# Vector-engine schedule of the per-hop edge scan: interleaving the batch stages and thinning the waits between dependent Vector instructions

A Trainium2 kernel in raw Bass, reviewed for correctness before it was run.

## The reference

~~~python
import numpy as np
import jax
import jax.numpy as jnp
def _softmax(x, axis=-1):
    return jax.nn.softmax(x, axis=axis)
def _gelu(x):
    return jax.nn.gelu(x, approximate=True)
def _silu(x):
    return jax.nn.silu(x)
def _sigmoid(x):
    return jax.nn.sigmoid(x)
def _layernorm(x, axis=-1, eps=1e-05):
    m = jnp.mean(x, axis=axis, keepdims=True)
    v = jnp.var(x, axis=axis, keepdims=True)
    return (x - m) / jnp.sqrt(v + eps)
def _scatter_add(tgt, idx, src, axis=0):
    return tgt.at[idx].add(src)
def _segment_sum(src, seg, n):
    return jax.ops.segment_sum(src, seg, n)
kernel_name = 'mk_gnn_resnorm_d1_gnn_r8_b59937'
def setup_inputs(seed: int=0):
    np.random.seed(seed)
    _w = jnp.asarray
    def _rec_inputs():
        import jax
        import jax.numpy as jnp
        _gk = jax.random.key(seed)
        x = 3.989e-05 + 0.1 * jax.random.normal(jax.random.fold_in(_gk, 1), (12500, 64), jnp.float32)
        _s = jax.random.randint(jax.random.fold_in(_gk, 2), (100000,), 0, 12500, jnp.int32)
        _d = jax.random.randint(jax.random.fold_in(_gk, 3), (100000,), 0, 12500, jnp.int32)
        _loop = jnp.arange(12500, dtype=jnp.int32)
        src = jnp.concatenate([_s, _d, _loop])
        dst = jnp.concatenate([_d, _s, _loop])
        _o = jnp.argsort(dst, stable=True)
        src = src[_o]
        dst = dst[_o]
        edge_type_64 = jax.random.randint(jax.random.fold_in(_gk, 12), (212500,), 0, 64, jnp.int32)
        return (x, src, dst, edge_type_64)
    x, src, dst, edge_type_64 = _rec_inputs()
    def _L0_gnn_setup():
        import jax, jax.numpy as jnp
        import numpy as np
        N_HOPS = 2
        NEG_SLOPE = 0.2
        def _hop(emb, head, tail, rel_e, W, N):
            a_input = jnp.concatenate([emb[head], emb[tail]], axis=-1)
            e = jnp.sum(a_input @ W * rel_e, axis=-1)
            e = jax.nn.leaky_relu(e, NEG_SLOPE)
            seg_max = jax.ops.segment_max(e, head, num_segments=N)
            ex = jnp.exp(e - seg_max[head])
            denom = jax.ops.segment_sum(ex, head, num_segments=N)
            alpha = ex / denom[head]
            agg = jax.ops.segment_sum(emb[tail] * alpha[:, None], head, num_segments=N)
            return agg + emb
        key = jax.random.key(seed)
        k1, k2, k3, k4, k5 = jax.random.split(key, 5)
        N, E, D, R = (12500, 200000, 64, 64)
        edge_index = jax.random.randint(k1, (2, E), 0, N, dtype=jnp.int64)
        edge_type = jax.random.randint(k2, (E,), 0, R, dtype=jnp.int64)
        entity_emb = jax.random.normal(k3, (N, D), dtype=jnp.float32) * 0.1
        relation_emb = jax.random.normal(k4, (R, D), dtype=jnp.float32) * 0.1
        W = jax.random.normal(k5, (2 * D, D), dtype=jnp.float32) * 0.1
        return {'edge_index': edge_index, 'edge_type': edge_type, 'entity_emb': entity_emb, 'relation_emb': relation_emb, 'W': W}
    _L0_gnn_all = _L0_gnn_setup()
    _L0_gnn_in = {k: v for k, v in _L0_gnn_all.items() if k in ('relation_emb', 'W')}
    del _L0_gnn_all
    return {'x': x, 'src': src, 'dst': dst, 'edge_type_64': edge_type_64, 'L0_gnn_relation_emb': _L0_gnn_in['relation_emb'], 'L0_gnn_W': _L0_gnn_in['W']}
def reference(x, src, dst, edge_type_64, L0_gnn_relation_emb, L0_gnn_W):
    import jax
    import jax.numpy as jnp
    def _L0_gnn_ref(edge_index, edge_type, entity_emb, relation_emb, W):
        import jax, jax.numpy as jnp
        import numpy as np
        N_HOPS = 2
        NEG_SLOPE = 0.2
        def _hop(emb, head, tail, rel_e, W, N):
            a_input = jnp.concatenate([emb[head], emb[tail]], axis=-1)
            e = jnp.sum(a_input @ W * rel_e, axis=-1)
            e = jax.nn.leaky_relu(e, NEG_SLOPE)
            seg_max = jax.ops.segment_max(e, head, num_segments=N)
            ex = jnp.exp(e - seg_max[head])
            denom = jax.ops.segment_sum(ex, head, num_segments=N)
            alpha = ex / denom[head]
            agg = jax.ops.segment_sum(emb[tail] * alpha[:, None], head, num_segments=N)
            return agg + emb
        head, tail = (edge_index[0], edge_index[1])
        N = entity_emb.shape[0]
        rel_e = relation_emb[edge_type]
        res = entity_emb
        emb = entity_emb
        for _ in range(N_HOPS):
            emb = _hop(emb, head, tail, rel_e, W, N)
            norm = jnp.maximum(jnp.linalg.norm(emb, axis=-1, keepdims=True), 1e-12)
            emb = emb / norm
            res = 0.5 * res + emb
        return res
    edge_index = jnp.stack([src, dst])
    x = _layernorm(x + _L0_gnn_ref(edge_index, edge_type_64, x, L0_gnn_relation_emb, L0_gnn_W), axis=-1)
    return x
_drawn_inputs = setup_inputs
def setup_inputs(seed=0):
    import zlib
    import numpy as np
    out = dict(_drawn_inputs(seed))
    spreads = {}
    factors = {'L0_gnn_relation_emb': 4.163, 'L0_gnn_W': 4.238}
    for name, (base, spread) in spreads.items():
        noise = np.random.default_rng([zlib.crc32(name.encode()), seed]).standard_normal(out[name].shape)
        drawn = base * np.exp(spread * noise) if base else spread * noise
        out[name] = jnp.asarray(drawn.astype(out[name].dtype))
    for name, factor in factors.items():
        out[name] = (out[name] * factor).astype(out[name].dtype)
    return out
~~~

## The kernel before

This version passed the check below.

Parts that the change does not touch are left out, as marked.

~~~python
import concourse.bass as bass
from concourse import mybir
from contextlib import ExitStack
def gnn_kernel(nc, x, src, dst, etype, rel, W, out):
    f32, i32, bf16 = mybir.dt.float32, mybir.dt.int32, mybir.dt.bfloat16
    ALU, ACT, AX = mybir.AluOpType, mybir.ActivationFunctionType, mybir.AxisListType
    L = 128
    N, D = x.shape
    E = src.shape[0]
    T = rel.shape[0]
    HOPS = 2
    NB = -(-(N + 1) // L)
    NP = NB * L
    COLS = -(-E // (L * 64)) * 64
    EP = L * COLS
    KB = COLS // L
    NL = N - (NB - 1) * L
    NEG = -1.0e30
    FAR = float(1 << 22)
    V = D + 1
    S = V + 1
    RW = D + T + 3
    TAIL, TYPE, HEAD = D + T, D + T + 1, D + T + 2
    rec = nc.dram_tensor("rec_sorted", [EP + 1, RW], f32, kind="Internal").ap()
    x_head = nc.dram_tensor("head_rows", [EP, T], f32, kind="Internal").ap()
    tq = nc.dram_tensor("tail_rows", [NP, D + T], f32, kind="Internal").ap()
    pt = nc.dram_tensor("p_rows", [NP, T], f32, kind="Internal").ap()
    states = nc.dram_tensor("edge_states", [EP, S], f32, kind="Internal").ap()
    ctx = ExitStack()
    with ctx:
        def sem(name):
            return ctx.enter_context(nc.semaphore(name))
        def sb(scope, name, shape, dt=f32):
            return scope.enter_context(nc.sbuf_tensor(name, shape, dt))
        def pb(scope, name, shape, dt=f32):
            return scope.enter_context(nc.psum_tensor(name, shape, dt))
        def reached(step, k):
            return not isinstance(step, int) or step >= k
        class Chain:
            def __init__(self, eng, s, start=0, turn=None):
                self.eng, self.sem, self.n, self.base, self.turn = eng, s, start, 0, turn
            def __call__(self, ins):
                ins.then_inc(self.sem, 1)
                self.n += 1
                self.eng.wait_ge(self.sem, self.base + self.n)
                if self.turn is not None:
                    self.eng.sem_inc(self.turn, 1)
        def rounds(eng, chain, n, links, body, peel=1):
            for i in range(peel):
                body(i)
            before = chain.n
            with eng.Fori(peel, n) as i:
                chain.base = (i - peel) * links
                body(i)
                assert chain.n == before + links, chain.n - before
            chain.n, chain.base = before + (n - peel) * links, 0
        ident = sb(ctx, "ident", [L, L])
        identb = sb(ctx, "identb", [L, L], bf16)
        pcol = sb(ctx, "pcol", [L, 1])
        iotap = sb(ctx, "iotap", [L, T, 2], bf16)
        trif = sb(ctx, "trif", [L, L])
        trib = sb(ctx, "trib", [L, L], bf16)
        onesf = sb(ctx, "onesf", [L, L])
        pbase = sb(ctx, "pbase", [L, 1])
        base = sb(ctx, "base", [L, NB])
        cnt = sb(ctx, "cnt", [L, NB])
        startix = sb(ctx, "startix", [L, NB], i32)
        endix = sb(ctx, "endix", [L, NB], i32)
        has = sb(ctx, "has", [L, NB])
        emb = sb(ctx, "emb", [L, NB, D])
        wqp = sb(ctx, "wqp", [D, 2 * T])
        psc_sem, pcar, hf_ok, six_ok = sem("p_scattered"), sem("p_carried"), sem("hf_ok"), sem("six_ok")
        pcarry = sb(ctx, "pcarry", [L, T])
        tail_state = sb(ctx, "tail_state", [L, S])
        tmp3 = sb(ctx, "tmp3", [L, NB])
        tails = sb(ctx, "tails", [L, COLS], i32)
        types = sb(ctx, "types", [L, COLS], bf16)
        keep = sb(ctx, "keep", [L, COLS])
        neg = sb(ctx, "neg", [L, COLS])
        fixix = sb(ctx, "fixix", [L, 1], i32)
        hfirst = sb(ctx, "hfirst", [L, 1], i32)
        cutT = sb(ctx, "cutT", [S, L])
        res = sb(ctx, "res", [L, NB, D])
        dve_links, act_links, pe_links, pool_links = (sem(n) for n in ("dve_links", "act_links", "pe_links", "pool_links"))
        turns, pe_turns, sp_turns = sem("pool_turns"), sem("pe_turns"), sem("sp_turns")
        chain_at = {"dve": 0, "act": 0, "pool": 0}
        def one_hot(table, digits, width, q, r):
            return nc.vector.tensor_tensor(
                table[:, r, :, :, :], iota2[:, 0:width, :].unsqueeze(1).to_broadcast([L, 2, width, 2]),
                digits[:, bass.ds(4 * q, 4)].rearrange("p (a c) -> p a c", c=2).unsqueeze(2).to_broadcast([L, 2, width, 2]),
                ALU.is_equal)
        tables = ExitStack()
        ps = sb(tables, "ps0", [L, NB, T])
# ... lines 94 to 102 left out
        HR = Q4 // 8
# ... lines 104 to 108 left out
        ZR = COLS // 16
        x_zero = sem("x_zero")
        tqw, node_T, node_e, node_m, node_q = (sem(n) for n in ("tqw", "node_T", "node_e", "node_m", "node_q"))
        hloads, loads, const, wqp_ok = (sem(n) for n in ("hloads", "loads", "const", "wqp_ok"))
        with ExitStack() as s0:
            raw = sb(s0, "raw", [L, 3, KB, L], i32)
# ... lines 115 to 118 left out
            headi, digit = tails, res[:, :, :].rearrange("p b d -> p (b d)")[:, 0:COLS].bitcast(i32)
            t0b, uf = keep[:, 0:Q4], neg
            psA = [pb(s0, f"psA{k}", [L, 4 * L]) for k in range(4)]
            psw = pb(s0, "psw", [L, 4 * L])
            pads, rawf_ok, tr_ok, ev_ok, w_tr, w_ev, win_tr, win_ev, lim_ok, lim_tr = (sem(n) for n in (
                "pads", "rawf_ok", "tr_ok", "ev_ok", "w_tr", "w_ev", "win_tr", "win_ev", "lim_ok", "lim_tr"))
            GT = KB // 4 + 1
            full = (KB - 1) * L * L
            rows, rest = divmod(E - full, L)
            NPARTS = 2 + (rest > 0)
            n_loads = 2 * NPARTS + 6
            WC = COLS // 4
# ... lines 131 to 150 left out
            def _(gp):
# ... lines 152 to 157 left out
                gp.wait_ge(pads, 6)
                nc.gpsimd.affine_select(out=ident[:, :], in_=onesf[:, :], pattern=[[-1, L]], compare_op=ALU.is_equal,
                                        fill=0.0, base=0, channel_multiplier=1).then_inc(const, 1)
                nc.gpsimd.affine_select(out=trif[:, :], in_=onesf[:, :], pattern=[[1, L]], compare_op=ALU.is_gt,
                                        fill=0.0, base=0, channel_multiplier=-1).then_inc(const, 1)
                nc.gpsimd.iota(iota2[:, :, :], pattern=[[1, L], [0, 2]], base=0, channel_multiplier=0,
                               allow_small_or_imprecise_dtypes=True).then_inc(const, 1)
                nc.gpsimd.iota(iotap[:, :, :], pattern=[[1, T], [0, 2]], base=0, channel_multiplier=0,
                               allow_small_or_imprecise_dtypes=True).then_inc(const, 1)
                nc.gpsimd.iota(pbase[:, :], pattern=[[0, 1]], base=0, channel_multiplier=COLS,
                               allow_small_or_imprecise_dtypes=True).then_inc(const, 1)
                nc.gpsimd.iota(pcol[:, :], pattern=[[0, 1]], base=0, channel_multiplier=1,
                               allow_small_or_imprecise_dtypes=True).then_inc(const, 1)
            @block.tensor
# ... lines 172 to 207 left out
            def _(dve):
# ... lines 209 to 233 left out
                link(nc.vector.tensor_scalar(lim[:, 3:4], lim[:, 1:2], float(L), None, ALU.is_lt))
                nc.vector.tensor_tensor(lim[:, 4:5], lim[:, 2:3], lim[:, 3:4], ALU.mult).then_inc(lim_ok, 1)
                dve.wait_ge(lim_tr, 1)
                link(nc.vector.tensor_scalar(lim[:, 5:6], psw[:, 0:1], L - 0.5, None, ALU.is_ge))
# ... lines 238 to 242 left out
        with ExitStack() as s1:
# ... lines 244 to 256 left out
            def _(sp):
                sp.wait_ge(z_ok, 1)
                with sp.Fori(0, ZR) as i:
                    sp.dma_start(xz[:, bass.ds(i * 16 * T, 16 * T)], zeros[:, :]).then_inc(x_zero, 16)
                sp.dma_start(tq[:, 0:D].rearrange("(b p) d -> p b d", p=L), emb[:, :, :]).then_inc(tqw, 16)
                sp.wait_ge(node_q, NB // 2)
# ... lines 263 to 294 left out
            def _(act):
                with act.Fori(1, NB // 2 + 1) as i:
                    b = 2 * i - 2
                    nc.scalar.copy(stage[:, :, :], emb[:, bass.ds(b, 2), :]).then_inc(stg_ok, 1)
                    act.wait_ge(node_T, i)
                    nc.scalar.copy(eT[:, :, :], psE[:, 0:2, :]).then_inc(node_e, 1)
                    act.wait_ge(node_m, i)
                    nc.scalar.copy(qs[:, bass.ds(b, 2), :], psQ[:, 0:2, 0:T])
                    nc.scalar.copy(ps[:, bass.ds(b, 2), :], psQ[:, 0:2, T:2 * T]).then_inc(node_q, 1)
            @block.vector
            def _(dve):
# ... lines 306 to 324 left out
        with ExitStack() as s3:
            scratch = res[:, :, :].rearrange("p b d -> p (b d)")
            RB = 16 * L
# ... lines 328 to 349 left out
            OUT = 8 * 16
            RR = Q4 // 8
            block = s3.enter_context(nc.Block())
            @block.sync
            def _(sp):
                def windows(i):
                    for u in range(8):
# ... lines 357 to 360 left out
                        t0 = sp.value_load(t0i[0:1, bass.ds(q, 1)], min_val=0, max_val=NP - L)
                        sp.dma_start(win[:, u % 4, 0, :], tq[bass.ds(t0, L), :]).then_inc(win_ok[u % 4], 16)
                fits = sp.alloc_register("fits_sp")
                sp.reg_load(fits, flag[0:1, 0:1])
# ... lines 365 to 418 left out
            def _(dve):
                link = Chain(dve, dve_links, chain_at["dve"])
                def counts(q, u):
# ... lines 422 to 424 left out
                    nc.vector.tensor_tensor(ring_r[:, u % 4, :, :], psH[:, :, 0:NB],
                                            ring_r[:, (u - 1) % 4, 3:4, :].to_broadcast([L, 4, NB]), ALU.add).then_inc(r_ok, 1)
                def priors(q, u):
                    dve.wait_ge(same_ok, q + 1)
                    nc.vector.scalar_tensor_tensor(prior[:, u % 2, :, :], psS[:, :, :], 2.0,
                                                   trib[:, :].unsqueeze(1).to_broadcast([L, 4, L]),
                                                   ALU.is_equal, ALU.mult).then_inc(s_ok, 1)
                def ranks(q, u, i):
                    g, k = (u // 2) % 4, u % 2
# ... lines 434 to 439 left out
                    link(nc.vector.tensor_tensor(masked[:, :, :].rearrange("p (a c) v -> p a c v", c=2),
                                                 psG[:, :, 0:NB].rearrange("p (a c) v -> p a c v", c=2),
                                                 pairb[:, u % 4, :, :, :].rearrange("p a v c -> p a c v"), ALU.mult))
                    nc.vector.tensor_reduce(rank[:, :], masked[:, :, :], AX.X, ALU.add).then_inc(m_ok, 1)
                    dve.wait_ge(m_ok, q + 1)
                    last = nc.vector.tensor_copy(rankix[:, g, 4 * k:4 * k + 4], rank[:, :])
                    if k == 1:
                        last.then_inc(grp_ok, 1)
                def body(i):
                    for u in range(8):
                        q = 8 * i + u
                        if u % 4 == 0:
                            if reached(q, 8):
                                dve.wait_ge(rmm_ok, q - 4)
                                dve.sem_inc(dve_turns, 1)
                            nc.vector.tensor_copy(tix[:, u // 4, :], recc[:, 0, bass.ds(4 * q, 16)]).then_inc(tix_ok, 1)
                        one_hot(pairl, hl, L, q, u % 4)
                        one_hot(pairb, hb, NB, q, u % 4)
# ... lines 458 to 473 left out
            def _(pe):
# ... lines 475 to 500 left out
                def rows_of(q, u, n, fit):
                    pe.wait_ge(win_ok[u % 4], (16 if fit else 64) * n)
                    if reached(q, 2):
                        pe.wait_ge(row_out, q - 1)
# ... lines 505 to 606 left out
        J = 16
        B = COLS // J
        BR = B // 4
# ... lines 610 to 622 left out
        NG = 7
        NS = NB // NG
        for hop in range(HOPS):
            with ExitStack() as s6:
                ix = sb(s6, f"ix{hop}", [L, 4, J], i32)
                sorted_rows = hop == 0
                G = sb(s6, f"G{hop}", [L, 4, J, RW if sorted_rows else D + T])
                Xb = sb(s6, f"Xb{hop}", [L, 2, J, T])
                Pin = sb(s6, f"Pin{hop}", [L, 2, T, J + 1])
                KE = sb(s6, f"KE{hop}", [L, 2, T, J + 1])
                Pex = sb(s6, f"Pex{hop}", [L, 2, T, J + 1])
                U = sb(s6, f"U{hop}", [L, 2, J, T])
# ... lines 635 to 641 left out
                WR = sb(s6, f"WR{hop}", [L, V, J + 1])
                AE = sb(s6, f"AE{hop}", [L, 2, V, J + 1])
                ST = sb(s6, f"ST{hop}", [L, 2, V, J + 1])
                OR = sb(s6, f"OR{hop}", [L, 2, J, S])
# ... lines 646 to 657 left out
                def _(sp):
                    def load(b, u, i):
                        if reached(b, 2):
                            sp.wait_ge(pin_ok, hb0 + b - 1)
                            sp.sem_inc(sp_turns, 1)
                        sp.dma_start(Xb[:, u % 2, :, :], xv[:, bass.ds(b * J, J), :]).then_inc(xl[u % 2], 16)
                    def store(b, u, i):
                        sp.wait_ge(or_ok, hb0 + b + 1)
                        sp.sem_inc(sp_turns, 1)
                        sp.dma_start(sv[:, bass.ds(b * J, J), :], OR[:, u % 2, :, :]).then_inc(so[u % 2], 16)
                    def records(b, u):
                        if reached(b, 4):
                            sp.wait_ge(gfree, hb0 + b - 3)
                            sp.sem_inc(sp_turns, 1)
                        sp.dma_start(G[:, u % 4, :, :], rv[:, bass.ds(b * J, J), :]).then_inc(recl[u % 4], 16)
                    if sorted_rows:
                        sp.dma_start(G[:, 3, J - 1, TAIL:RW], rec[0:EP, :].rearrange("(p j) k -> p j k", p=L)[:, 0, TAIL:RW]).then_inc(prevh, 16)
# ... lines 675 to 678 left out
                    def body(i, last=False):
                        for u in range(4):
                            b = 4 * i + u
                            if not (last and u >= 1):
                                load(b + 3, u + 3, i)
                                if sorted_rows:
                                    records(b + 3, u + 3)
                            if reached(b, 2):
# ... lines 687 to 696 left out
                def _(gp):
                    link = Chain(gp, pool_links, turn=turns)
                    def tail_logits(b, u):
                        gp.wait_ge(pex_ok, b + 1)
                        gp.sem_inc(turns, 1)
                        if reached(b, 2):
                            gp.wait_ge(a_ok, b - 1)
                            gp.sem_inc(turns, 1)
                        nc.gpsimd.tensor_tensor(U[:, u % 2, :, :], Pex[:, u % 2, :, 1:J + 1].rearrange("p t j -> p j t"),
                                                G[:, u % 4, :, D:D + T], ALU.add).then_inc(u_ok, 1)
                    def weighted(b, u):
                        gp.wait_ge(m_set, b + 1)
                        gp.sem_inc(turns, 1)
                        if reached(b, 1):
                            gp.wait_ge(st_ok, b)
                            gp.sem_inc(turns, 1)
                        nc.gpsimd.tensor_tensor(WR[:, 0:D, 1:J + 1], G[:, u % 4, :, 0:D].rearrange("p j f -> p f j"),
                                                ew[:, u % 2, 1:2, :].to_broadcast([L, D, J]), ALU.mult).then_inc(gfree, 1)
                    def from_records(i, last=False):
                        for u in range(4):
                            b = 4 * i + u
                            if reached(b, 1):
                                weighted(b - 1, u - 1)
                            if not (last and u == 3):
                                tail_logits(b + 1, u + 1)
                    def gathers(i):
                        for u in range(4):
                            b = 4 * i + u
                            if reached(b, 4):
                                gp.wait_ge(gfree, hb0 + b - 3)
                                gp.sem_inc(turns, 1)
                            gp.wait_ge(ix_ok, b + 1)
                            gp.sem_inc(turns, 1)
                            for j in range(J):
                                nc.gpsimd.indirect_dma_start(
                                    G[:, u, j, :], None, tq, bass.IndirectOffsetOnAxis(ap=ix[:, u, j:j + 1], axis=0),
                                    bounds_check=NP - 1, oob_is_err=False).then_inc(gath[u], 16)
                    if sorted_rows:
                        nc.gpsimd.iota(jota[:, :], pattern=[[1, COLS]], base=0, channel_multiplier=0,
                                       allow_small_or_imprecise_dtypes=True).then_inc(seg_sum, 1)
                        tail_logits(0, 0)
                        rounds(gp, link, BR - 1, 0, from_records)
                        from_records(BR - 1, True)
                        weighted(B - 1, 3)
                    else:
                        rounds(gp, link, BR, 0, gathers)
                if sorted_rows:
                    @block.tensor
                    def _(pe):
# ... lines 746 to 748 left out
                def _(act):
                    def pin(b, u, i):
                        act.wait_ge(xl[u % 2], 16 * (hr0 * 2 + 2 * i + u // 2 + 1))
                        if reached(b, 2):
                            act.wait_ge(pex_ok, hb0 + b - 1)
                        if sorted_rows:
                            act.wait_ge(seg_ok, b + 1)
                            nc.scalar.copy(tails[:, bass.ds(b * J, J)], G[:, u % 4, :, TAIL])
                            nc.scalar.copy(types[:, bass.ds(b * J, J)], G[:, u % 4, :, TYPE])
                        nc.scalar.copy(Pin[:, u % 2, :, 1:J + 1], Xb[:, u % 2, :, :].rearrange("p j t -> p t j"))
                        nc.scalar.copy(KE[:, u % 2, :, 1:J + 1],
                                       keep[:, bass.ds(b * J, J)].unsqueeze(1).to_broadcast([L, T, J])).then_inc(pin_ok, 1)
                    def weigh(b, u):
                        act.wait_ge(a_ok, hb0 + b + 1)
                        nc.scalar.activation(ew[:, u % 2, :, :], aw[:, u % 2, :, :], ACT.Exp).then_inc(m_set, 1)
                        act.wait_ge(m_set, hb0 + b + 1)
                        nc.scalar.copy(AE[:, u % 2, :, 1:J + 1],
                                       ew[:, u % 2, 0:1, :].to_broadcast([L, V, J])).then_inc(ae_ok, 1)
                    def pack(b, u, i):
                        act.wait_ge(st_ok, hb0 + b + 1)
                        if reached(b, 2):
                            act.wait_ge(so[u % 2], 16 * (hr0 * 2 + 2 * i + u // 2))
                        nc.scalar.copy(OR[:, u % 2, :, 0:V], ST[:, u % 2, :, 1:J + 1].rearrange("p f j -> p j f"))
                        nc.scalar.copy(OR[:, u % 2, :, V], Mx[:, u % 4, 1:J + 1]).then_inc(or_ok, 1)
                    def body(i, last=False):
                        for u in range(4):
                            b = 4 * i + u
                            if reached(b, 1):
                                weigh(b - 1, u - 1)
                            if not (last and u >= 2):
                                pin(b + 2, u + 2, i)
                            if reached(b, 2):
                                pack(b - 2, u - 2, i)
                    act.wait_ge(z_set, hop + 1)
                    pin(0, 0, 0)
                    pin(1, 1, 0)
                    body(0)
                    with act.Fori(1, BR - 1) as i:
                        body(i)
                    body(BR - 1, True)
                    weigh(B - 1, 3)
                    pack(B - 2, 2, BR - 1)
                    pack(B - 1, 3, BR - 1)
                @block.vector
                def _(dve):
                    link = Chain(dve, dve_links, chain_at["dve"])
                    def stage_ix(b, u):
                        if sorted_rows:
                            return
                        nc.vector.tensor_copy(ix[:, u % 4, :], tails[:, bass.ds(b * J, J)]).then_inc(ix_ok, 1)
                    def segments(b, step, i):
                        if not sorted_rows:
                            return
                        u = step % 4
                        dve.wait_ge(recl[u], 16 * (i + step // 4 + 1))
                        nc.vector.tensor_tensor(keep[:, bass.ds(b * J, 1)], G[:, u, 0:1, HEAD], G[:, (u - 1) % 4, J - 1:J, HEAD], ALU.is_equal)
                        link(nc.vector.tensor_tensor(keep[:, bass.ds(b * J + 1, J - 1)], G[:, u, 1:J, HEAD], G[:, u, 0:J - 1, HEAD], ALU.is_equal))
                        nc.vector.tensor_scalar(neg[:, bass.ds(b * J, J)], keep[:, bass.ds(b * J, J)], -NEG, NEG, ALU.mult, ALU.add).then_inc(seg_ok, 1)
                    def expand(b, u):
                        p, pp = u % 2, (u - 1) % 2
                        dve.wait_ge(pin_ok, hb0 + b + 1)
                        if reached(b, 1):
                            dve.wait_ge(pex_ok, hb0 + b)
                        link(nc.vector.tensor_copy(Pin[:, p, :, 0:1],
                                                   Pex[:, pp, :, J:J + 1] if reached(b, 1) else pcarry[:, :].unsqueeze(2)))
                        flat = lambda a: a[:, p, :, :].rearrange("p t j -> p (t j)")
                        nc.vector.tensor_tensor_scan(flat(Pex), flat(KE), flat(Pin), 0.0, ALU.mult, ALU.add).then_inc(pex_ok, 1)
                    def picks(b, u, i):
                        p = u % 2
                        link(nc.vector.tensor_tensor(OHt[:, :, :, :], iotap[:, :, :].unsqueeze(1).to_broadcast([L, J // 2, T, 2]),
                                                     types[:, bass.ds(b * J, J)].rearrange("p (a c) -> p a c", c=2).unsqueeze(2).to_broadcast([L, J // 2, T, 2]),
                                                     ALU.is_equal))
                        if sorted_rows:
                            dve.wait_ge(u_ok, b + 1)
                        else:
                            dve.wait_ge(gath[u], 16 * J * (i + 1))
                            dve.wait_ge(pex_ok, hb0 + b + 1)
                            link(nc.vector.tensor_tensor(U[:, p, :, :], Pex[:, p, :, 1:J + 1].rearrange("p t j -> p j t"),
                                                         G[:, u, :, D:D + T], ALU.add))
                        sums_of = U[:, p, :, :].rearrange("p (a c) t -> p a c t", c=2)
                        link(nc.vector.tensor_tensor(sums_of, sums_of, OHt[:, :, :, :].rearrange("p a t c -> p a c t"), ALU.mult))
                        link(nc.vector.tensor_reduce(er[:, :], U[:, p, :, :], AX.X, ALU.add))
                    def softmax(b, u):
                        p = u % 2
                        link(nc.vector.scalar_tensor_tensor(el[:, :], er[:, :], 0.2, er[:, :], ALU.mult, ALU.max))
                        link(nc.vector.tensor_copy(Mx[:, u, 0:1], Mx[:, (u - 1) % 4, J:J + 1]))
                        link(nc.vector.tensor_tensor_scan(Mx[:, u, 1:J + 1], neg[:, bass.ds(b * J, J)], el[:, :],
                                                          Mx[:, u, 0:1], ALU.add, ALU.max))
                        link(nc.vector.tensor_tensor(dd[:, :], Mx[:, u, 0:J], neg[:, bass.ds(b * J, J)], ALU.add))
                        nc.vector.tensor_tensor(aw[:, p, 0, :], dd[:, :], Mx[:, u, 1:J + 1], ALU.subtract)
                        nc.vector.tensor_tensor(aw[:, p, 1, :], el[:, :], Mx[:, u, 1:J + 1], ALU.subtract).then_inc(a_ok, 1)
                    def sums(b, u):
                        p, pp = u % 2, (u - 1) % 2
                        dve.wait_ge(ae_ok, hb0 + b + 1)
                        if not sorted_rows:
                            nc.vector.tensor_tensor(WR[:, 0:D, 1:J + 1], G[:, u % 4, :, 0:D].rearrange("p j f -> p f j"),
                                                    ew[:, p, 1:2, :].to_broadcast([L, D, J]), ALU.mult).then_inc(gfree, 1)
                        nc.vector.tensor_copy(WR[:, D, 1:J + 1], ew[:, p, 1, :])
                        link(nc.vector.tensor_copy(WR[:, :, 0:1], ST[:, pp, :, J:J + 1]))
                        dve.wait_ge(gfree, hb0 + b + 1)
                        flat = lambda a: a[:, p, :, :].rearrange("p t j -> p (t j)")
                        nc.vector.tensor_tensor_scan(flat(ST), flat(AE), WR[:, :, :].rearrange("p t j -> p (t j)"),
                                                     0.0, ALU.mult, ALU.add).then_inc(st_ok, 1)
                        dve.wait_ge(st_ok, hb0 + b + 1)
                    def body(i, last=False):
                        for u in range(4):
                            b = 4 * i + u
                            if not (last and u >= 2):
                                stage_ix(b + 2, u + 2)
                            picks(b, u, i)
                            if not (last and u == 3):
                                expand(b + 1, u + 1)
                            softmax(b, u)
                            if not (last and u >= 2):
                                segments(b + 2, u + 2, i)
                            if reached(b, 1):
                                sums(b - 1, u - 1)
                    stage_ix(0, 0)
                    stage_ix(1, 1)
                    nc.vector.memset(Mx[:, 3, :], NEG)
                    nc.vector.memset(ST[:, 1, :, :], 0.0)
                    for k in range(2):
                        nc.vector.memset(KE[:, k, :, 0:1], 0.0)
                        link(nc.vector.memset(AE[:, k, :, 0:1], 0.0))
                    nc.vector.memset(dd[:, 0:1], 0.0).then_inc(z_set, 1)
                    if sorted_rows:
                        dve.wait_ge(prevh, 16)
                        segments(0, 0, 0)
                        segments(1, 1, 0)
                    expand(0, 0)
                    body(0)
                    before = link.n
                    LINKS = 4 * 10
                    with dve.Fori(1, BR - 1) as i:
                        link.base = (i - 1) * LINKS
                        body(i)
                        assert link.n == before + LINKS, link.n - before
                    link.n, link.base = before + (BR - 2) * LINKS, 0
                    body(BR - 1, True)
                    sums(B - 1, 3)
                    nc.vector.tensor_copy(tail_state[:, 0:V], ST[:, 1, :, J])
                    nc.vector.tensor_copy(tail_state[:, V:S], Mx[:, 3, J:J + 1])
                    link(nc.vector.memset(dd[:, 0:1], 0.0))
                    if sorted_rows:
                        dve.wait_ge(seg_sum, 1)
                        link(nc.vector.scalar_tensor_tensor(jota[:, :], keep[:, :], float(COLS), jota[:, :], ALU.mult, ALU.add))
                        link(nc.vector.tensor_reduce(m1[:, 0:1], jota[:, 1:COLS], AX.X, ALU.min))
                        link(nc.vector.tensor_scalar(m1[:, 1:2], m1[:, 0:1], float(COLS), -1.0, ALU.min, ALU.add))
                        link(nc.vector.tensor_tensor(m1[:, 2:3], m1[:, 1:2], pbase[:, :], ALU.add))
                        nc.vector.tensor_copy(fixix[:, :], m1[:, 2:3])
                        link(nc.vector.tensor_reduce(m1[:, 3:4], neg[:, :], AX.X, ALU.min))
                        nc.vector.tensor_copy(cut[:, :], m1[:, 3:4].to_broadcast([L, S])).then_inc(cut_ok, 1)
                        dve.wait_ge(cutT_ok, 1)
                        link(nc.vector.tensor_copy(cutT[:, :], psx[0:S, 0:L]))
                    chain_at["dve"] = link.n
            with ExitStack() as s7:
                final = hop == HOPS - 1
                mbc = sb(s7, f"mbc{hop}", [L, S])
                tT = sb(s7, f"tT{hop}", [S, L])
                mT = sb(s7, f"mT{hop}", [S, L])
                MC = sb(s7, f"MC{hop}", [S, L + 1])
                CV = sb(s7, f"CV{hop}", [S, L + 1])
                aw2 = sb(s7, f"aw2{hop}", [S, 2, L])
                ew2 = sb(s7, f"ew2{hop}", [S, 2, L])
                carr = sb(s7, f"carr{hop}", [L, S])
                mcar = sb(s7, f"mcar{hop}", [L, 1])
                fr = sb(s7, f"fr{hop}", [L, S])
                mm = sb(s7, f"mm{hop}", [L, 3])
                me = sb(s7, f"me{hop}", [L, 2])
                R = sb(s7, f"R{hop}", [L, NB, S])
                tmp = sb(s7, f"tmp{hop}", [L, 2, NG, D])
                st = sb(s7, f"st{hop}", [L, 8, NB])
                eTn = sb(s7, f"eTn{hop}", [D, 2, NG, L])
                qn = sb(s7, f"qn{hop}", [L, NB, T])
                pn = sb(s7, f"pn{hop}", [L, NB, T])
                psm = pb(s7, f"psm{hop}", [L, 4, L])
                psE = pb(s7, f"psEn{hop}", [L, 8, L])
                psQ = [pb(s7, f"psQn{hop}{k}", [L, 8, 2 * T]) for k in range(2)]
                block = s7.enter_context(nc.Block())
                def part(g):
                    return slice(g * NG, (g + 1) * NG)
                @block.tensor
                def _(pe):
# ... lines 932 to 936 left out
                    nc.tensor.transpose(psm[:, 3, 0:S], MC[:, 0:L], ident[0:S, 0:S]).then_inc(cvT_ok, 1)
                    if not final:
                        for g in range(NS):
                            pe.wait_ge(e_new, g + 1)
# ... lines 941 to 952 left out
                def _(act):
# ... lines 954 to 971 left out
                    for g in range(NS + 1):
                        if final:
# ... lines 974 to 979 left out
                            if g < NS:
                                root(g, lots0 + 2 * g, 1)
                        else:
                            if g < NS:
                                square(g, g, emb)
                                root(g, g, 1)
                            if g > 1:
                                tables_out(g - 2)
                    if not final:
                        tables_out(NS - 1)
                @block.gpsimd
                def _(gp):
# ... lines 992 to 999 left out
                    for b in range(NB):
                        nc.gpsimd.indirect_dma_start(
                            R[:, b, :], None, states, bass.IndirectOffsetOnAxis(ap=endix[:, b:b + 1], axis=0),
                            bounds_check=EP - 1, oob_is_err=False).then_inc(rows_ok[b // NG], 16)
                    if not final:
                        for b in range(NB):
                            if b % NG == 0:
# ... lines 1007 to 1011 left out
                        nc.gpsimd.indirect_dma_start(
                            pcarry[:, :], None, pt, bass.IndirectOffsetOnAxis(ap=hfirst[:, 0:1], axis=0),
                            bounds_check=NP - 1, oob_is_err=False).then_inc(pcar, 16)
                        gp.wait_ge(pcar, 32)
                        gp.wait_ge(psc_sem, 32 * NB)
                @block.vector
                def _(dve):
                    link = Chain(dve, dve_links, chain_at["dve"])
                    nc.vector.tensor_copy(mbc[:, :], tail_state[:, V:S].to_broadcast([L, S])).then_inc(tl_ok, 1)
                    dve.wait_ge(tlT_ok, hop + 1)
                    nc.vector.tensor_copy(tT[:, :], psm[0:S, 0, :])
# ... lines 1023 to 1030 left out
                    link(nc.vector.tensor_tensor(tT[:, :], tT[:, :], ew2[:, 1, :], ALU.mult))
                    nc.vector.tensor_tensor_scan(CV[:, 1:L + 1], ew2[:, 0, :], tT[:, :], CV[:, 0:1], ALU.mult, ALU.add).then_inc(cv_ok, 1)
                    dve.wait_ge(cvT_ok, hop + 1)
                    nc.vector.tensor_copy(carr[:, :], psm[:, 2, 0:S])
# ... lines 1035 to 1043 left out
                    def over(col, g):
                        return st[:, col, part(g)].unsqueeze(2).to_broadcast([L, NG, D])
                    def flat(a, g):
                        return a[:, part(g), :].rearrange("p b d -> p (b d)")
                    def gather(g):
# ... lines 1049 to 1053 left out
                    def sum_up(g, lot, scale, low, op):
                        dve.wait_ge(sqr_ok, lot + 1)
                        link(nc.vector.tensor_reduce(st[:, 3, part(g)], tmp[:, lot % 2, :, :], AX.X, ALU.add))
                        nc.vector.tensor_scalar(st[:, 5 if op == ALU.add else 1, part(g)], st[:, 3, part(g)], scale, low, ALU.mult, op).then_inc(sq_ok, 1)
                    def unit(g, lot):
                        dve.wait_ge(sr_ok, lot + 1)
# ... lines 1060 to 1069 left out
                    def normal(g, lot):
                        dve.wait_ge(sr_ok, lot + 1)
                        link(nc.vector.reciprocal(st[:, 7, part(g)], st[:, 6, part(g)]))
                        nc.vector.tensor_tensor(res[:, part(g), :], res[:, part(g), :], over(7, g), ALU.mult).then_inc(out_ok, 1)
                    if final:
                        for g in range(NS + 1):
# ... lines 1076 to 1115 left out
_INS = ["x", "src", "dst", "edge_type_64", "L0_gnn_relation_emb", "L0_gnn_W"]
def kernel(**inputs):
# ... lines 1118 to 1123 left out
    for name in _INS:
        a = _np.ascontiguousarray(inputs[name])
        arrays[f"in_{name}_dram"] = a
        args.append(nc.dram_tensor(f"in_{name}_dram", a.shape, _mybir.dt.from_np(a.dtype), kind="ExternalInput").ap())
    shape = inputs["x"].shape
    out = nc.dram_tensor("out_dram", shape, _mybir.dt.float32, kind="ExternalOutput").ap()
# ... lines 1130 to 1133 left out
~~~

## The change

The Vector engine's work on a batch of edges used to run as separate stages, with a completion wait after nearly every instruction. The change splits those stages into smaller pieces (`starts`, `lows`, `carry`, `expand`, `entries`, `sums`) and interleaves them in one `step`, so that independent instructions from neighbouring batches fill the gaps while a dependent one completes. A new `Chain.mark` increments the link semaphore without waiting at once, and the wait comes just before the result is needed. Links per batch fall from 10 to 6 in the sorted hop and 7 in the gathered hop.

~~~diff
--- before.py
+++ after.py
@@ -44,8 +44,12 @@
                 self.n += 1
                 self.eng.wait_ge(self.sem, self.base + self.n)
                 if self.turn is not None:
                     self.eng.sem_inc(self.turn, 1)
+            def mark(self, ins):
+                ins.then_inc(self.sem, 1)
+                self.n += 1
+                return self.base + self.n
         def rounds(eng, chain, n, links, body, peel=1):
             for i in range(peel):
                 body(i)
             before = chain.n
@@ -795,75 +799,79 @@
                     def stage_ix(b, u):
                         if sorted_rows:
                             return
                         nc.vector.tensor_copy(ix[:, u % 4, :], tails[:, bass.ds(b * J, J)]).then_inc(ix_ok, 1)
-                    def segments(b, step, i):
-                        if not sorted_rows:
-                            return
+                    def starts(b, step, i):
                         u = step % 4
                         dve.wait_ge(recl[u], 16 * (i + step // 4 + 1))
                         nc.vector.tensor_tensor(keep[:, bass.ds(b * J, 1)], G[:, u, 0:1, HEAD], G[:, (u - 1) % 4, J - 1:J, HEAD], ALU.is_equal)
-                        link(nc.vector.tensor_tensor(keep[:, bass.ds(b * J + 1, J - 1)], G[:, u, 1:J, HEAD], G[:, u, 0:J - 1, HEAD], ALU.is_equal))
+                        return nc.vector.tensor_tensor(keep[:, bass.ds(b * J + 1, J - 1)], G[:, u, 1:J, HEAD], G[:, u, 0:J - 1, HEAD], ALU.is_equal)
+                    def lows(b):
                         nc.vector.tensor_scalar(neg[:, bass.ds(b * J, J)], keep[:, bass.ds(b * J, J)], -NEG, NEG, ALU.mult, ALU.add).then_inc(seg_ok, 1)
-                    def expand(b, u):
-                        p, pp = u % 2, (u - 1) % 2
+                    def carry(b, u):
                         dve.wait_ge(pin_ok, hb0 + b + 1)
                         if reached(b, 1):
                             dve.wait_ge(pex_ok, hb0 + b)
-                        link(nc.vector.tensor_copy(Pin[:, p, :, 0:1],
-                                                   Pex[:, pp, :, J:J + 1] if reached(b, 1) else pcarry[:, :].unsqueeze(2)))
+                        return nc.vector.tensor_copy(Pin[:, u % 2, :, 0:1],
+                                                     Pex[:, (u - 1) % 2, :, J:J + 1] if reached(b, 1) else pcarry[:, :].unsqueeze(2))
+                    def expand(b, u):
+                        flat = lambda a: a[:, u % 2, :, :].rearrange("p t j -> p (t j)")
+                        nc.vector.tensor_tensor_scan(flat(Pex), flat(KE), flat(Pin), 0.0, ALU.mult, ALU.add).then_inc(pex_ok, 1)
+                    def entries(b, u):
+                        dve.wait_ge(ae_ok, hb0 + b + 1)
+                        if reached(b, 1):
+                            dve.wait_ge(st_ok, hb0 + b)
+                        nc.vector.tensor_copy(WR[:, D, 1:J + 1], ew[:, u % 2, 1, :])
+                        return nc.vector.tensor_copy(WR[:, :, 0:1], ST[:, (u - 1) % 2, :, J:J + 1])
+                    def sums(b, u):
+                        p = u % 2
+                        if not sorted_rows:
+                            nc.vector.tensor_tensor(WR[:, 0:D, 1:J + 1], G[:, u % 4, :, 0:D].rearrange("p j f -> p f j"),
+                                                    ew[:, p, 1:2, :].to_broadcast([L, D, J]), ALU.mult).then_inc(gfree, 1)
+                        dve.wait_ge(gfree, hb0 + b + 1)
                         flat = lambda a: a[:, p, :, :].rearrange("p t j -> p (t j)")
-                        nc.vector.tensor_tensor_scan(flat(Pex), flat(KE), flat(Pin), 0.0, ALU.mult, ALU.add).then_inc(pex_ok, 1)
-                    def picks(b, u, i):
+                        nc.vector.tensor_tensor_scan(flat(ST), flat(AE), WR[:, :, :].rearrange("p t j -> p (t j)"),
+                                                     0.0, ALU.mult, ALU.add).then_inc(st_ok, 1)
+                    def step(b, u, i, ahead, behind):
                         p = u % 2
-                        link(nc.vector.tensor_tensor(OHt[:, :, :, :], iotap[:, :, :].unsqueeze(1).to_broadcast([L, J // 2, T, 2]),
-                                                     types[:, bass.ds(b * J, J)].rearrange("p (a c) -> p a c", c=2).unsqueeze(2).to_broadcast([L, J // 2, T, 2]),
-                                                     ALU.is_equal))
+                        one_hots = nc.vector.tensor_tensor(
+                            OHt[:, :, :, :], iotap[:, :, :].unsqueeze(1).to_broadcast([L, J // 2, T, 2]),
+                            types[:, bass.ds(b * J, J)].rearrange("p (a c) -> p a c", c=2).unsqueeze(2).to_broadcast([L, J // 2, T, 2]),
+                            ALU.is_equal)
+                        link(carry(b + 1, u + 1) if ahead >= 1 else one_hots)
                         if sorted_rows:
                             dve.wait_ge(u_ok, b + 1)
                         else:
                             dve.wait_ge(gath[u], 16 * J * (i + 1))
-                            dve.wait_ge(pex_ok, hb0 + b + 1)
                             link(nc.vector.tensor_tensor(U[:, p, :, :], Pex[:, p, :, 1:J + 1].rearrange("p t j -> p j t"),
                                                          G[:, u, :, D:D + T], ALU.add))
-                        sums_of = U[:, p, :, :].rearrange("p (a c) t -> p a c t", c=2)
-                        link(nc.vector.tensor_tensor(sums_of, sums_of, OHt[:, :, :, :].rearrange("p a t c -> p a c t"), ALU.mult))
-                        link(nc.vector.tensor_reduce(er[:, :], U[:, p, :, :], AX.X, ALU.add))
-                    def softmax(b, u):
-                        p = u % 2
+                        pairs = U[:, p, :, :].rearrange("p (a c) t -> p a c t", c=2)
+                        link(nc.vector.tensor_tensor(pairs, pairs, OHt[:, :, :, :].rearrange("p a t c -> p a c t"), ALU.mult))
+                        nc.vector.tensor_copy(Mx[:, u, 0:1], Mx[:, (u - 1) % 4, J:J + 1])
+                        raw_logits = link.mark(nc.vector.tensor_reduce(er[:, :], U[:, p, :, :], AX.X, ALU.add))
+                        if ahead >= 1:
+                            expand(b + 1, u + 1)
+                        if sorted_rows and ahead >= 2:
+                            starts(b + 2, u + 2, i)
+                        dve.wait_ge(dve_links, raw_logits)
                         link(nc.vector.scalar_tensor_tensor(el[:, :], er[:, :], 0.2, er[:, :], ALU.mult, ALU.max))
-                        link(nc.vector.tensor_copy(Mx[:, u, 0:1], Mx[:, (u - 1) % 4, J:J + 1]))
+                        if sorted_rows and ahead >= 2:
+                            lows(b + 2)
                         link(nc.vector.tensor_tensor_scan(Mx[:, u, 1:J + 1], neg[:, bass.ds(b * J, J)], el[:, :],
                                                           Mx[:, u, 0:1], ALU.add, ALU.max))
+                        if behind:
+                            entries(b - 1, u - 1)
                         link(nc.vector.tensor_tensor(dd[:, :], Mx[:, u, 0:J], neg[:, bass.ds(b * J, J)], ALU.add))
                         nc.vector.tensor_tensor(aw[:, p, 0, :], dd[:, :], Mx[:, u, 1:J + 1], ALU.subtract)
                         nc.vector.tensor_tensor(aw[:, p, 1, :], el[:, :], Mx[:, u, 1:J + 1], ALU.subtract).then_inc(a_ok, 1)
-                    def sums(b, u):
-                        p, pp = u % 2, (u - 1) % 2
-                        dve.wait_ge(ae_ok, hb0 + b + 1)
-                        if not sorted_rows:
-                            nc.vector.tensor_tensor(WR[:, 0:D, 1:J + 1], G[:, u % 4, :, 0:D].rearrange("p j f -> p f j"),
-                                                    ew[:, p, 1:2, :].to_broadcast([L, D, J]), ALU.mult).then_inc(gfree, 1)
-                        nc.vector.tensor_copy(WR[:, D, 1:J + 1], ew[:, p, 1, :])
-                        link(nc.vector.tensor_copy(WR[:, :, 0:1], ST[:, pp, :, J:J + 1]))
-                        dve.wait_ge(gfree, hb0 + b + 1)
-                        flat = lambda a: a[:, p, :, :].rearrange("p t j -> p (t j)")
-                        nc.vector.tensor_tensor_scan(flat(ST), flat(AE), WR[:, :, :].rearrange("p t j -> p (t j)"),
-                                                     0.0, ALU.mult, ALU.add).then_inc(st_ok, 1)
-                        dve.wait_ge(st_ok, hb0 + b + 1)
+                        if behind:
+                            sums(b - 1, u - 1)
                     def body(i, last=False):
                         for u in range(4):
                             b = 4 * i + u
                             if not (last and u >= 2):
                                 stage_ix(b + 2, u + 2)
-                            picks(b, u, i)
-                            if not (last and u == 3):
-                                expand(b + 1, u + 1)
-                            softmax(b, u)
-                            if not (last and u >= 2):
-                                segments(b + 2, u + 2, i)
-                            if reached(b, 1):
-                                sums(b - 1, u - 1)
+                            step(b, u, i, min(2, 3 - u) if last else 2, reached(b, 1))
                     stage_ix(0, 0)
                     stage_ix(1, 1)
                     nc.vector.memset(Mx[:, 3, :], NEG)
                     nc.vector.memset(ST[:, 1, :, :], 0.0)
@@ -872,21 +880,25 @@
                         link(nc.vector.memset(AE[:, k, :, 0:1], 0.0))
                     nc.vector.memset(dd[:, 0:1], 0.0).then_inc(z_set, 1)
                     if sorted_rows:
                         dve.wait_ge(prevh, 16)
-                        segments(0, 0, 0)
-                        segments(1, 1, 0)
+                        for b in range(2):
+                            link(starts(b, b, 0))
+                            lows(b)
+                    link(carry(0, 0))
                     expand(0, 0)
                     body(0)
                     before = link.n
-                    LINKS = 4 * 10
+                    LINKS = 4 * (6 if sorted_rows else 7)
                     with dve.Fori(1, BR - 1) as i:
                         link.base = (i - 1) * LINKS
                         body(i)
                         assert link.n == before + LINKS, link.n - before
                     link.n, link.base = before + (BR - 2) * LINKS, 0
                     body(BR - 1, True)
+                    link(entries(B - 1, 3))
                     sums(B - 1, 3)
+                    dve.wait_ge(st_ok, hb0 + B)
                     nc.vector.tensor_copy(tail_state[:, 0:V], ST[:, 1, :, J])
                     nc.vector.tensor_copy(tail_state[:, V:S], Mx[:, 3, J:J + 1])
                     link(nc.vector.memset(dd[:, 0:1], 0.0))
                     if sorted_rows:
~~~

## The check

The check is the build for the chip, then a run in the instruction-level simulator with its race detector on. The run must end, and the outputs must be finite and agree with the reference within bounds. The ways it can end:

A. it passes
B. a data race: two accesses to the same memory (SBUF, PSUM or DRAM) that nothing orders, a PSUM bank conflict among them
C. a semaphore race: a wait that different increments can meet, or an increment or clear that is not ordered with a wait and can change what the wait sees
D. deadlock or hang: instructions wait on each other for ever, whether the build finds the cycle, the simulator stops, or the run times out
E. NaN or inf turns up in an output or on the way
F. wrong values: finite, but they differ from the reference by more than the check allows
G. a read of memory that was never written or still holds another tile's data, or an access out of bounds
H. the build refuses the kernel: no space, an operand or instruction that the hardware rules do not allow, or a check of the builder such as low-precision accumulation
I. the chip stops the program with an error

## The review, before the run

A Vector instruction that reads what an earlier Vector instruction wrote needs a semaphore wait or an explicit drain between them; the Trainium skill's VectorE page says that the automatic DRAIN after every Vector op does not make this safe. The version that passed already lets a later instruction's increment cover earlier ones: only the second write of `aw` increments `a_ok`. The review therefore asks whether each dependence has a covering wait.

**Link counts.** A sorted step has carry, multiply, `mark`, `el`, the `Mx` scan and `dd`, which makes 6. The gathered hop adds the `U` add, which makes 7. `LINKS = 4 * (6 if sorted_rows else 7)` matches the assert. Between `mark` and `dve.wait_ge(dve_links, raw_logits)` only `expand` (`pex_ok`) and `starts` (no increment) are issued, so only the reduce can meet that value. With `ahead == 0`, `link(one_hots)` takes the carry's place.

**Pin, Pex.** `carry(b+1)` waits for `pin_ok` at hb0+b+2 and `pex_ok` at hb0+b+1. It is linked before `expand(b+1)`, and the link also covers `one_hots`. `Pex[(b+1)%2]` was last read by the Pool add for b-1 (`u_ok` b+1 is already waited) and by the linked `carry(b)`.

**Dropped `pex_ok` wait in the gathered hop.** `carry` supplies it while `ahead >= 1`. In step B-1 there is no carry, so `U` reads `Pex` with no explicit wait. However, `expand(B-1)` was issued in step B-2 before that step's `link(el)`, whose completion covers it. This place deserves the least trust, and it holds.

**types.** `one_hots` for b runs after the `pin_ok` wait of `carry(b)` in the previous step.

**keep, neg.** `lows(b+2)` follows `link(el)`, which follows `starts(b+2)`, so `keep` is complete. `neg[b]` was written two steps earlier. In the prologue, `link(starts)` and `link(carry(0, 0))` cover both.

**Mx, er, el.** The column-0 copy precedes the marked reduce, so the wait on `raw_logits` covers it before the scan. `Mx[u]` was last read by ACT in `pack(b-4)`. The `ae_ok` wait of step b-1 shows `weigh(b-2)` done, and that follows `pack(b-4)` on ACT. The `er` and `el` rewrites come after links that cover their last readers.

**WR, ST.** `entries(b-1)` waits for `st_ok` at hb0+b-1, so scan b-2 has finished reading `WR` and writing `ST`. Its two copies are covered by `link(dd)` before the scan in `sums`. Pool writes `WR[:, 0:D, 1:J+1]`, which is disjoint from row D and column 0. `ST[(b-1)%2]` was read by `pack(b-3)`, which ACT runs before `weigh(b-1)`, already waited through `ae_ok`. The epilogue has `link(entries(B - 1, 3))` and then `st_ok` at hb0+B before `tail_state`.

**ew, AE, aw.** ACT's `weigh(b+1)` needs `a_ok` at hb0+b+2. Vector issues that after the `gfree` wait and scan of b-1 in step b, so Pool and Vector have finished with the old slot.

**G slots.** `starts(b+2)` now precedes `a_ok` b+1. Slot b+1 is refilled by `records(b+5)`, which waits for `weighted(b+1)` and so comes after step b+1. The `prevh` slot is still protected by the `pin_ok` wait in `load(3)`.

**Deadlock.** The earlier `carry(b+1)` needs `pin(b+1)`. That needs `lows(b+1)` from step b-1, `a_ok` b-1 and `st_ok` b-3, all already issued. The earlier `starts(b+2)` needs `records(b+2)`, hence `weighted(b-2)`, hence `a_ok` b-1 and `st_ok` b-2. No cycle appears.

**Edges and numerics.** `min(2, 3 - u)` gives 2, 2, 1, 0, so nothing past B-1 is touched. Negative `u - 1` gives the right parities. Operands, shapes and arithmetic are unchanged, and no new memory is used.

Chances: A 86%, B 6%, C 2%, D 2%, E 0.5%, F 2%, G 0.5%, H 0.5%, I 0.5%.
Forecast: A.

## The result

The version passed the check.

## Which parts matter

Each of these was run through the same check:

- the change without its part at lines 840 to 852 (from `def sums(b, u):`) of the kernel before: deadlocked ("DeadlockException: Deadlock detected! / simulate(): machine quiescent with 17 timeline(s) still parked — deadlock: /   core 0 I-4556: parked on SemWait { wait: SyncWait { sync_type: semaphore, id: 167, ant_name: Some("gfree"), wait_mode: sem_ge_imm, wait_value: Some(2), wait_reg: None }, receive_overhead_ns: 0 }")

## Why

The change moves Vector instructions past one another and removes waits. By the reading below, each dependent pair examined still has a waited semaphore value between writer and reader, in several places the increment of a later Vector instruction. The run with one part left out shows how tightly `st_ok` and `gfree` are coupled. The other places below rest on reading the code plus the pass of the whole.

**The scan chain.** Before its two copies, `entries(b - 1, u - 1)` waits for `ae_ok` and then, from batch 1 on, executes `dve.wait_ge(st_ok, hb0 + b)` with its own batch as `b`. The previous scan has therefore finished reading `WR` and writing `ST` before column 0 and row D of `WR` are rewritten. The two copies are complete after the following `link` on `dd`. Only then does `sums(b - 1, u - 1)` issue the scan that increments `st_ok`.

**The run that deadlocked.** Leaving out lines 840 to 852 restores the old `def sums` and removes the call under `if behind:`. The call must be gone: the old `sums` contains a `link`, so calling it in each step would break `assert link.n == before + LINKS` instead.

Counting hop 0 from there, the steps on the Vector queue come first and the only remaining call, `sums(B - 1, 3)`, comes after all of them. In step 2, `entries(1, 1)` waits for `st_ok` at 1. The only instruction that could raise it lies later on the same queue. Pool's `weighted(0)` has raised `gfree` to 1, and `weighted(1)` waits for `st_ok` at 1 as well. On the sync queue, `records(5, …)` comes after `records(4, …)` and waits for `gfree` at 5 - 3 = 2. That fits the printed `gfree` wait with value 2. The message does not name the engine, so this match is by arithmetic.

**The deferred wait.** `raw_logits = link.mark(...)` returns `self.base + self.n`, the same expression that `__call__` waits on. Between the mark and `dve.wait_ge(dve_links, raw_logits)`, `expand` increments only `pex_ok` and `starts` increments nothing. No other increment can meet that value. Dropping the wait would leave no completion wait between the reduce's write of `er` and the `el` instruction's read of it (not run).

**Link counts.** A sorted step has six links: `carry`, the multiply, the mark, `el`, the `Mx` scan and `dd`. The gathered hop adds the `U` add. Leaving `LINKS` at 40 would fail the assert while the kernel is traced (not run).

**Instructions covered by a later link.** `one_hots` has no increment of its own while `ahead >= 1`; the link on `carry` covers it. In the last step, `link(carry(b + 1, u + 1) if ahead >= 1 else one_hots)` links `one_hots` itself. Without that branch, in the sorted hop no Vector increment would stand between `one_hots` and the multiply that reads `OHt`; in the gathered hop the linked `U` add would still come between them (not run). The `Mx` column copy is covered by the marked reduce, and the second instruction of `starts` by `link` on `el` before `lows(b + 2)`.

**The dropped `pex_ok` wait.** In the gathered hop, `carry` for the next batch waits for the current `Pex`. In the last batch the `el` link of the step before covers `expand`, which was issued earlier.

**Slots of `aw`, `ew` and `AE`.** Step b + 1 writes `aw` after `entries(b, …)`, which has waited for `ae_ok` of batch b and `st_ok` of batch b - 1. Pool's read of `ew` is covered by the `gfree` wait in `sums`.

The evidence does not test any of these waits one by one, except that the loop needs the `sums` call. It also does not show whether the new order is faster.

## On a chip

The pass leaves open whether a later Vector instruction's increment also covers the writes of earlier Vector instructions that carry none, as with `one_hots` before the linked `carry`. The Trainium skill's VectorE page says that a same-engine read-after-write without a semaphore can read stale data and that, in the cases measured, a semaphore or one intervening Vector instruction removed it, but it does not state this exact form. No chip run is shown.

## The review in hindsight

The forecast was right. What decided it was taking each removed wait and naming the one that now covers it: for the scan, "`entries(b-1)` waits for `st_ok` at hb0+b-1, so scan b-2 has finished reading `WR` and writing `ST`". By the count above, that is the semaphore on which the Vector queue stalls in the partial run. The count of 6 and 7 links and the check that nothing else increments between `mark` and its wait closed two other risks.

One step could have named a more direct wait. For the slots of `ew` and `AE` the review said Vector "issues that after the `gfree` wait and scan of b-1 in step b, so Pool and Vector have finished with the old slot". For the scan's read of `AE` that rests on the review's premise that a later Vector increment covers earlier instructions. A line that shows it without that premise is `dve.wait_ge(st_ok, hb0 + b)` in `entries`, executed in step b + 1 before `a_ok` is raised. The conclusion stands, and the review had already cited that wait elsewhere.

## What to carry to other kernels

When a change thins waits on one engine, take each dependent pair and name the increment and the wait that now cover it, including in the last, shortened step where a covering instruction may be absent. The Trainium skill's VectorE page gives the reason: program order alone does not make a same-engine read-after-write safe. When a stage is split in two, check that both halves are still called on every trip: here a step with `entries` but without `sums` deadlocked, and the printed wait was on `gfree` rather than on the `st_ok` that was never raised.
